# A change to a kernel

A Trainium2 kernel in raw Bass. Each change is traced through the code before it is run; then its result is given, and at the end why.

## The inputs

From the reference program:

~~~python
kernel_name = 'mk_gnn_ffn_d2_gnn_r8_5fb8da'
~~~

The reference program's inputs, by name, type and shape:

~~~text
x: float32 [6250, 256]
src: int32 [100000]
dst: int32 [100000]
L0_gnn_weight: float32 [256, 256]
L0_gnn_attn_l: float32 [4, 64]
L0_gnn_attn_r: float32 [4, 64]
L0_ffn_router_w1: float32 [256, 128]
L0_ffn_router_b1: float32 [128]
L0_ffn_router_w2: float32 [128, 6]
L0_ffn_router_b2: float32 [6]
L0_ffn_expert_w1: float32 [6, 256, 256]
L0_ffn_expert_b1: float32 [6, 256]
L0_ffn_expert_w2: float32 [6, 256, 256]
L0_ffn_expert_b2: float32 [6, 256]
L0_ffn_expert_w3: float32 [6, 256, 256]
L0_ffn_expert_b3: float32 [6, 256]
L1_gnn_W: float32 [256, 256]
L1_gnn_att_src: float32 [4, 64]
L1_gnn_att_dst: float32 [4, 64]
L1_gnn_bias: float32 [256]
L1_ffn_Wg: float32 [256, 8]
L1_ffn_bg: float32 [8]
L1_ffn_W1: float32 [8, 256, 1024]
L1_ffn_b1: float32 [8, 1024]
L1_ffn_W2: float32 [8, 1024, 256]
L1_ffn_b2: float32 [8, 256]
~~~

## The kernel

This version passes the check below. Parts that the changes do not touch are left out, as marked.

~~~python
import concourse.bass as bass
from concourse import mybir
from contextlib import ExitStack
F32 = mybir.dt.float32
I32 = mybir.dt.int32
F32R = mybir.dt.float32r
BF16 = mybir.dt.bfloat16
ALU = mybir.AluOpType
ACT = mybir.ActivationFunctionType
AX = mybir.AxisListType
P = 128
NODES, DIM = 6250, 256
EDGES = 100000
HEADS, CH = 4, 64
TILES = -(-NODES // P)
# ... lines 16 to 21 left out
MT = 256
SUB = MT // P
# ... lines 24 to 30 left out
AHEAD = 5
NT = (2 * NODES) // MT + E1 + 2
NT1 = NT + AHEAD + 1
# ... lines 34 to 55 left out
def freed(eng, sem, n):
    eng.wait_ge(sem, n + 1)
# ... lines 58 to 68 left out
def gnn_moe(nc, out, x, src, dst, L0_gnn_weight, L0_gnn_attn_l, L0_gnn_attn_r, L0_ffn_router_w1, L0_ffn_router_b1, L0_ffn_router_w2, L0_ffn_router_b2, L0_ffn_expert_w1, L0_ffn_expert_b1, L0_ffn_expert_w2, L0_ffn_expert_b2, L0_ffn_expert_w3, L0_ffn_expert_b3, L1_gnn_W, L1_gnn_att_src, L1_gnn_att_dst, L1_gnn_bias, L1_ffn_Wg, L1_ffn_bg, L1_ffn_W1, L1_ffn_b1, L1_ffn_W2, L1_ffn_b2):
    with ExitStack() as whole:
        K = Shared()
        K.nc = nc
        def tools(stack, tag):
            def sb(name, shape, dt=F32):
                return stack.enter_context(nc.sbuf_tensor(f"{tag}_{name}", shape, dt))
            def pb(name, shape, dt=F32):
                return stack.enter_context(nc.psum_tensor(f"{tag}_{name}", shape, dt))
# ... lines 78 to 81 left out
            def sem(name, software=False):
                if software:
                    return whole.enter_context(nc.semaphore(f"{tag}_{name}"))
# ... lines 85 to 88 left out
            return sb, pb, sem
# ... lines 90 to 92 left out
        K.banks, K.phase, K.used = ([], []), 0, []
        K.clear_last = clear_last
        K.tools = tools
        sb, pb, sem = tools(whole, "g")
        def dram(name, shape, dt=F32):
            return nc.dram_tensor(name, shape, dt, kind="Internal").ap()
        K.T0 = dram("xt_ar", [TILES * P, DIM + 4])
        K.AL = dram("al", [TILES * P, 4])
        K.T1 = dram("h_as", [TILES * P, DIM + 4])
        K.XS = dram("slot_rows", [DUMP + 2 * P, WIDE0])
        K.ROWS = dram("gate_rows", [NODEROWS + P, WIDE1])
        K.out = out
        K.YS = dram("expert_out", [2 * NODEROWS + 2 * MT, DIM])
        K.SRCP = dram("src_padded", [EDGES + SE], I32)
        K.DSTP = dram("dst_padded", [EDGES + SE])
        K.GR = dram("granule_range", [2, NGRAN])
        K.RP = dram("half_range", [2 * TILES, 2])
        K.RT = dram("tile_range", [TILES, 2])
        K.X = sb("x", [P, TILES, DIM])
        K.ident = sb("ident", [P, P])
        K.iota = sb("iota", [P, 512])
        K.token = sb("token", [P, TILES])
        K.pid = sb("pid", [P, 1])
        K.valid = sb("valid", [P, 1])
        K.valids = sb("valids", [P, TILES, 1])
        K.dump = sb("dump", [P, TILES, 2])
        K.vneg = sb("vneg", [P, 1])
        K.eps = sb("eps", [P, 1])
        K.tri = sb("tri", [P, P], BF16)
        K.ones = sb("ones", [P, P], BF16)
        K.onesf = sb("onesf", [P, max(TILES, NT1)])
        K.upto = sb("upto", [P, P], BF16)
        K.slot = sb("slot", [P, MT], BF16)
        K.half = sb("half", [2 * TILES, 3])
        K.PAIRS = sb("pairs", [P, E1, 2 * TILES], BF16)
        K.RANK0 = sb("first_rank", [P, NT1])
        K.SPAN = sb("tile_span", [2 * TILES, E1, 2])
        K.LOOK = sb("look", [2 * TILES, E1, P + 2], BF16)
        K.POS = sb("slot_of", [P, TILES, 2], I32)
        K.TE = sb("slot_tiles", [P, NT1, 3], I32)
        K.WT = sb("weight_of", [P, TILES, 2])
        K.PADS = sb("pads", [P, E1], I32)
        K.LAST = sb("last_pair", [P, 1], I32)
        K.ET = sb("edge_steps", [1, TILES, 3], I32)
        K.MV = sb("mean_var", [P, TILES, 2])
        K.AD = sb("as_ad", [P, TILES, 8])
        K.dstI = sb("dst_first", [P, TILES], I32)
        K.srcI = sb("src_first", [P, TILES], I32)
        K.rawA = sb("raw_first", [P, KC * H1])
        K.rawL = sb("raw_last", [P, (H1 // P) * DIM])
        K.BA = sb("bias_hidden", [P, E1 * (H1 // P)])
        K.BL = sb("bias_last", [P, E1, DIM])
        K.weights = {"e0": Weights(K, "e0", sem, E0, H0, (L0_ffn_expert_w1, L0_ffn_expert_b1), (L0_ffn_expert_w3, L0_ffn_expert_b3),
                                   (L0_ffn_expert_w2, L0_ffn_expert_b2)),
                     "e1": Weights(K, "e1", sem, E1, H1, (L1_ffn_W1, L1_ffn_b1), (L1_ffn_W2, L1_ffn_b2))}
        K.w0 = sb("project_first", [P, KC, DIM + 8])
        K.att0 = sb("attend_first", [P, 2, DIM])
        K.w0_in = sem("project_first_in", software=True)
        K.x_in = [sem(f"x_in{b}", software=True) for b in range(2)]
        K.index_in = sem("index_in", software=True)
        K.x, K.src, K.dst = x, src, dst
        first = (L0_gnn_weight, L0_gnn_attn_r, L0_gnn_attn_l)
        setup(K, src, dst, first)
        with ExitStack() as early:
            K.edges = EdgeRanges(K, lambda name, shape, dt=F32: early.enter_context(nc.sbuf_tensor(f"g_{name}", shape, dt)), sem)
            project(K, "a0", "load", gat_weights=first)
# ... lines 159 to 173 left out
def load_projection(sp, w, att, gat_weights, w_in):
    wd, first, second = gat_weights
    for k in range(KC):
        sp.dma_start(w[:, k, 0:DIM], wd[k * P:(k + 1) * P, :]).then_inc(w_in, 16)
    for n, a in enumerate((first, second)):
        sp.dma_start(att[:, n, :], a.rearrange("h c -> (h c)").partition_broadcast(P)).then_inc(w_in, 16)
def setup(K, src, dst, first):
    nc = K.nc
    with ExitStack() as stack:
        sb, pb, sem = K.tools(stack, "s")
# ... lines 184 to 194 left out
        with nc.Block() as block:
# ... lines 196 to 249 left out
            def _(sp):
                sp.dma_start(dload[:, :], dst.rearrange("(p e) -> p e", p=EROWS)).then_inc(dst_in, 16)
                load_projection(sp, K.w0, K.att0, first, K.w0_in)
# ... lines 253 to 269 left out
class EdgeRanges:
    def __init__(self, K, sb, sem):
        self.K = K
        self.late = sb("late", [2 * TILES, 1])
        self.first = sb("first", [2 * TILES, 1])
        self.last = sb("last", [2 * TILES, 1])
# ... lines 276 to 292 left out
        K = self.K
# ... lines 294 to 302 left out
        K = self.K
# ... lines 304 to 311 left out
    def halves(self, v, part):
        nc, K = self.K.nc, self.K
        lo, hi, idx, first, last, late, some, top = self.lo, self.hi, self.idx, self.first, self.last, self.late, self.some, self.top
        ch = Chain(v, self.step, (0, 6, 8, 10)[part])
        if part == 0:
            v.wait_ge(self.ranges_in, 64)
            ch.link(nc.vector.tensor_scalar(late[:, :], K.pid[0:2 * TILES, :], float(TILES), None, ALU.is_ge))
            ch.link(nc.vector.tensor_scalar(first[:, :], late[:, :], -float(TILES * P), None, ALU.mult))
            ch.link(nc.vector.scalar_tensor_tensor(first[:, :], K.pid[0:2 * TILES, :], float(P), first[:, :], ALU.mult, ALU.add))
            ch.link(nc.vector.tensor_scalar(last[:, :], first[:, :], float(P - 1), None, ALU.add))
            ch.link(nc.vector.tensor_scalar(hi[:, :], hi[:, :], first[:, 0:1], None, ALU.is_ge))
# ... lines 323 to 327 left out
        if part == 2:
            ch.link(nc.vector.scalar_tensor_tensor(hi[:, :], idx[:, :], 1.0, hi[:, :], ALU.add, ALU.mult))
            ch.link(nc.vector.tensor_reduce(first[:, :], lo[:, :], AX.X, ALU.min))
        if part == 3:
            ch.link(nc.vector.tensor_reduce(top[:, :], hi[:, :], AX.X, ALU.max))
            ch.link(nc.vector.tensor_scalar(late[:, :], late[:, :], float(NGRAN - HALF), None, ALU.mult))
            ch.link(nc.vector.tensor_tensor(self.part[:, 0:1], first[:, :], late[:, :], ALU.add))
# ... lines 335 to 338 left out
        nc, K = self.K.nc, self.K
# ... lines 340 to 351 left out
        nc, K = self.K.nc, self.K
# ... lines 353 to 359 left out
def project(K, tag, pre, gat_weights=None, router=None):
    nc = K.nc
    with ExitStack() as stack:
        sb, pb, sem = K.tools(stack, tag)
# ... lines 364 to 377 left out
        else:
# ... lines 379 to 382 left out
            Y = sb("Y", [P, TILES, wide])
            pad = sb("pad", [P, 2, SUB, wide])
# ... lines 385 to 392 left out
            before = sb("before", [P, E], BF16)
# ... lines 394 to 396 left out
            pr = pb("pr", [P, 512])
        if router:
# ... lines 399 to 401 left out
            pR = [pb(f"pR{n}", [P, 512]) for n in range(2)]
# ... lines 403 to 413 left out
        pT = [pb(f"pT{n}", [P, 512]) for n in range(2)]
        pO = [pb(f"pO{n}", [P, 512]) for n in range(2)]
# ... lines 416 to 450 left out
        if routed:
# ... lines 452 to 455 left out
            end = sb("end", [P, E])
# ... lines 457 to 463 left out
            final = sb("final", [P, 1])
        def tables(ch):
# ... lines 466 to 481 left out
            ch.link(V.tensor_tensor_scan(end[:, :], K.onesf[:, 0:E], nt[:, :], 0.0, ALU.mult, ALU.add))
            ch.mark(V.tensor_scalar(c2[:, 1:NT], K.iota[:, 1:NT], 2.0, end[:, E - 1:E], ALU.mult, ALU.is_lt))
            ch.mark(V.tensor_scalar(ended[:, :], end[:, :], end[:, E - 1:E], None, ALU.is_lt))
            ch.link(V.tensor_tensor(cj[:, :, :], end[:, :].rearrange("p (o e) -> p o e", o=1).to_broadcast([P, NT, E]),
                                    K.iota[:, 0:NT].rearrange("p (j o) -> p j o", o=1).to_broadcast([P, NT, E]), ALU.is_le))
            ch.mark(V.tensor_reduce(half[:, :], c2[:, 1:NT], AX.X, ALU.add))
            ch.mark(V.tensor_reduce(final[:, :], ended[:, :], AX.X, ALU.add))
# ... lines 489 to 491 left out
            ch.mark(V.tensor_scalar(te[:, :, 0], te[:, :, 0], final[:, 0:1], None, ALU.min))
# ... lines 493 to 512 left out
        def tiles(t, n):
            return slice(t, t + n) if isinstance(t, int) else bass.ds(t, n)
        with nc.Block() as block:
            @block.sync
            def _(sp):
                if pre == "load":
                    pass
                elif gat_weights:
# ... lines 521 to 536 left out
                if routed:
# ... lines 538 to 540 left out
                    for e, r0 in enumerate([*ends, E * CAP]):
                        at = slice(r0, r0 + MT) if e == E else bass.ds(r0, MT)
                        sp.dma_start(XS[at, :].rearrange("(s p) d -> p s d", p=P), pad[:, e % 2, :, :]).then_inc(padded, 16)
                    sp.wait_ge(padded, 16 * (E + 1))
                def store(i):
                    r0, half = i * (BODY * P), (i % 2) * BODY
                    if not isinstance(i, int):
                        r0, half = sp.snap(r0), sp.snap(half)
                        rows, part = bass.ds(r0, BODY * P), bass.ds(half, BODY)
# ... lines 550 to 552 left out
                    if not isinstance(i, int):
# ... lines 554 to 562 left out
                def free(i):
                    sp.wait_ge(o_ready, i * BODY + (BODY + 2) if isinstance(i, int) else sp.snap(i * BODY + (BODY + 2)))
# ... lines 565 to 620 left out
            def _(v):
# ... lines 622 to 632 left out
                if routed:
                    for e in range(2):
                        nc.vector.memset(pad[:, e, :, 0:TO], 0.0)
                    nc.vector.tensor_scalar(pad[:, :, :, TO].rearrange("p e s -> p (e s)"), K.token[:, 0:2 * SUB],
# ... lines 637 to 710 left out
                def place(i):
# ... lines 712 to 755 left out
                    if router and (not isinstance(i, int) or i > 0):
# ... lines 757 to 762 left out
                def trip(i):
                    if not isinstance(i, int) or i + 1 < TRIPS:
# ... lines 765 to 767 left out
                    if not isinstance(i, int) or i + 2 < TRIPS:
# ... lines 769 to 791 left out
            def _(act):
# ... lines 793 to 799 left out
                with act.Fori(0, TRIPS) as i:
                    t0 = i * BODY
                    half = act.snap((i % 2) * BODY) if gat_weights else None
                    def take(j):
                        if gat_weights:
# ... lines 805 to 809 left out
                            if pre != "load":
                                nc.scalar.activation(K.AD[:, bass.ds(t0 + j, 1), :].rearrange("p o d -> p (o d)"),
                                                     pO[j % 2][:, DIM:DIM + 8], ACT.Copy)
                            nc.scalar.activation(og[:, bass.ds(half + j, 1), :].rearrange("p o d -> p (o d)"), pO[j % 2][:, 0:NC], ACT.Copy).then_inc(o_ready, 1)
# ... lines 814 to 817 left out
                    for j in range(BODY):
# ... lines 819 to 824 left out
                        elif j and gat_weights:
# ... lines 826 to 833 left out
                    elif gat_weights:
# ... lines 835 to 839 left out
            def _(pe):
                def transpose(i, j):
                    pe.wait_ge(y_ready, i * BODY + j + 1)
                    freed(pe, yT_ready, i * BODY + max(0, j - 1))
                    for k in range(KC):
                        rows_of = (Y[:, tiles(i * BODY + j, 1), k * P:(k + 1) * P].rearrange("p o d -> p (o d)") if routed
                                   else yg[:, j, k * P:(k + 1) * P])
                        last = nc.tensor.transpose(pT[j % 2][:, k * P:(k + 1) * P], rows_of, K.ident[:, :])
                    last.then_inc(pT_ready, 1)
                def outputs(i, j, left, right, n):
                    if gat_weights:
                        freed(pe, o_ready, i * BODY + max(0, j - 1))
                    elif j == 0:
# ... lines 853 to 880 left out
                def trip(i):
                    for j in range(BODY + 2):
# ... lines 883 to 888 left out
                        if routed and j == 2 and (not isinstance(i, int) or i > 0):
# ... lines 890 to 906 left out
def gating(K, wg, bg):
    nc = K.nc
    with ExitStack() as stack:
        sb, pb, sem = K.tools(stack, "b1")
# ... lines 911 to 916 left out
        Y = sb("Y", [P, TILES, WIDE1])
# ... lines 918 to 937 left out
        end = sb("end", [P, E])
# ... lines 939 to 945 left out
        final = sb("final", [P, 1])
        pT = [pb(f"pT{n}", [P, 512]) for n in range(2)]
        pO = [pb(f"pO{n}", [P, 512]) for n in range(2)]
        pC = pb("pC", [P, E, P])
        pr = pb("pr", [P, 512])
        w_in = sem("w_in")
        x_out = sem("x_out")
# ... lines 953 to 971 left out
        with nc.Block() as block:
            @block.sync
            def _(sp):
# ... lines 975 to 978 left out
                sp.dma_start(K.out[0:full, :].rearrange("(t p) c -> p t c", p=P), K.X[:, 0:TILES - 1, :]).then_inc(x_out, 16)
                sp.dma_start(K.out[full:NODES, :], K.X[0:TAIL, TILES - 1, :]).then_inc(x_out, 16)
# ... lines 981 to 986 left out
                sp.wait_ge(x_out, 32)
# ... lines 988 to 993 left out
            def _(v):
# ... lines 995 to 1035 left out
                ch.mark(V.tensor_copy(K.LOOK[:, :, P:P + 1], K.half[:, 2:3].rearrange("p (o k) -> p o k", o=1).to_broadcast([2 * TILES, E, 1])))
# ... lines 1037 to 1061 left out
                ch.mark(V.scalar_tensor_tensor(K.LOOK[:, :, 0:P], pC[0:2 * TILES, :, :], K.half[:, 0:1],
# ... lines 1063 to 1070 left out
                ch.link(V.tensor_tensor_scan(end[:, :], K.onesf[:, 0:E], nt[:, :], 0.0, ALU.mult, ALU.add))
                ch.mark(V.tensor_scalar(c2[:, 1:NT], K.iota[:, 1:NT], 2.0, end[:, E - 1:E], ALU.mult, ALU.is_lt))
                ch.mark(V.tensor_scalar(ended[:, :], end[:, :], end[:, E - 1:E], None, ALU.is_lt))
                ch.link(V.tensor_tensor(cj[:, :, :], end[:, :].rearrange("p (o e) -> p o e", o=1).to_broadcast([P, NT1, E]),
                                        K.iota[:, 0:NT1].rearrange("p (j o) -> p j o", o=1).to_broadcast([P, NT1, E]), ALU.is_le))
                ch.mark(V.tensor_reduce(half[:, :], c2[:, 1:NT], AX.X, ALU.add))
                ch.mark(V.tensor_reduce(final[:, :], ended[:, :], AX.X, ALU.add))
                ch.link(V.tensor_reduce(te[:, :, 0:1], cj[:, :, :], AX.X, ALU.add))
                ch.mark(V.tensor_copy(K.LAST[:, :], half[:, :]))
                ch.mark(V.tensor_scalar(te[:, :, 0], te[:, :, 0], final[:, 0:1], None, ALU.min))
# ... lines 1081 to 1134 left out
class Weights:
    def __init__(self, K, tag, sem, E, H, first, last, middle=None):
        HC = H // P
        self.nc = K.nc
        rows = {"a": DIM, "l": H, "m": H}
        given = {"a": first, "l": last}
# ... lines 1141 to 1143 left out
        self.raw = {"a": K.rawA[:, 0:n].rearrange("p (k h) -> p k h", k=KC),
                    "l": K.rawL[:, 0:HC * DIM].rearrange("p (k d) -> p k d", k=HC)}
        self.bias = {"a": K.BA[:, 0:E * HC], "l": K.BL[:, 0:E, :]}
        if middle:
            self.raw["m"] = K.rawA[:, n:n + HC * H].rearrange("p (k h) -> p k h", k=HC)
            self.bias["m"] = K.BA[:, E * HC:2 * E * HC]
# ... lines 1150 to 1154 left out
    def load(self, gp, k, e):
        w, rows = self.of[k]
        if isinstance(e, int):
            at = slice(e * rows, (e + 1) * rows)
        else:
            row = self.nc.s_assert_within(gp.snap(e * rows), 0, w.shape[0] - rows, skip_runtime_bounds_check_because=
                                          "an expert's successor is loaded only where there is one")
            at = bass.ds(row, rows)
        gp.dma_start(self.raw[k], w[at, :].rearrange("(k p) h -> p k h", p=P)).then_inc(self.loaded[k], 16)
    def load_first(self, gp):
        for k in self.of:
            self.load(gp, k, 0)
    def load_biases(self, sp):
        for k, b in self.bias_of.items():
            if k == "l":
                sp.dma_start(self.bias[k], b.partition_broadcast(P)).then_inc(self.biases, 16)
            else:
                sp.dma_start(self.bias[k], b.rearrange("e (c p) -> p (e c)", p=P), allow_slow_non_contiguous=True).then_inc(self.biases, 16)
def experts(K, tag, E, H, func, deep):
    nc = K.nc
    HC = H // P
    D = 2 if deep else 1
    RING = 2 if deep else 4
    NP = 1 if deep else 2
    W = K.weights[tag]
    with ExitStack() as stack:
        sb, pb, sem = K.tools(stack, tag)
        def parts(name, shape):
            return [sb(f"{name}_{part}", shape, F32R) for part in ("high", "low")]
        WA = parts("WA", [P, KC, H])
        WM = parts("WM", [P, HC, H]) if deep else None
        WL = parts("WL", [P, HC, DIM])
        rawA, rawM, rawL = W.raw["a"], W.raw.get("m"), W.raw["l"]
        XS = K.XS
        xs = [sb(f"xs{b}", [P, SUB, WIDE0 if deep else WIDE1]) for b in range(2)]
        to_all = sb("to_all", [P, NT1, SUB], I32)
        share = sb("share", [P, NT1, SUB])
# ... lines 1192 to 1197 stand in the diff
        first_rows = [sb(f"first_rows{t}", [P, SUB], I32) for t in range(AHEAD)]
        rows_of = [sb(f"rows_of{b}", [P, SUB], I32) for b in range(2)]
        scaled = sb("scaled", [P, SUB, DIM])
        to = [sb(f"to{b}", [P, SUB], I32) for b in range(2)]
        xT = [parts(f"xT{b}", [P, KC, MT]) for b in range(2)]
        full = [sb(f"full{n}", [P, MT]) for n in range(4)]
        hT = [parts(f"hT{b}", [P, HC, MT]) for b in range(2)]
        mT = [parts(f"mT{b}", [P, HC, MT]) for b in range(2)] if deep else None
        ob = [sb(f"ob{b}", [P, SUB, DIM]) for b in range(2)]
        pX = [pb(f"pX{b}", [P, KC, MT]) for b in range(2)]
        pH = [pb(f"pH{n}", [P, 512]) for n in range(4)]
        pOs = pb("pO", [P, SUB, 512])
        pO = [pOs[:, n, :] for n in range(SUB)]
        pS = pOs[:, :, 256:256 + P + 1]
        wa_high, wa_split = sem("wa_high"), sem("wa_split")
        wm_high, wm_split = sem("wm_high"), sem("wm_split")
        wl_high, wl_split = sem("wl_high"), sem("wl_split")
        x_high = sem("x_high")
        x_in = [sem(f"x_in{b}", software=not deep) for b in range(2)]
        XIN = 16 if deep else 16 * SUB
        to_ready = sem("to_ready")
        pX_ready = sem("pX_ready")
        xT_ready = sem("xT_ready")
        tile_of_ready = sem("tile_of_ready")
        looked_up = sem("looked_up")
        search = sem("search")
        spanned = sem("spanned")
        rows_found = sem("rows_found")
        find_done = sem("find_done")
        scaled_ready = sem("scaled_ready")
        f_ready, fh_ready, fl_ready = sem("f_ready"), sem("fh_ready"), sem("fl_ready")
        m_ready, mh_ready, ml_ready = sem("m_ready"), sem("mh_ready"), sem("ml_ready")
        tile_done = sem("tile_done")
        o_ready = sem("o_ready")
        sent = [sem(f"sent{s}", software=True) for s in range(SUB)]
        passed = sem("passed")
        ob_free = sem("ob_free")
        def unit_done(eng, sem, g):
            eng.wait_ge(sem, g + 1 + RING)
        def slot_free(eng, sem, g):
            eng.wait_ge(sem, g + 1)
        def field(eng, t, c, top):
            at = slice(t, t + 1) if isinstance(t, int) else bass.ds(t, 1)
            return eng.value_load(K.TE[0:1, at, c:c + 1].rearrange("o a b -> o (a b)"), min_val=0, max_val=top)
        def expert(eng, t):
            return field(eng, t, 0, E - 1)
# ... lines 1244 to 1250 left out
        def blocks(w, p):
            n = HC // NP
            return w[:, p * n:(p + 1) * n, :]
        with nc.Block() as block:
            @block.gpsimd
            def _(gp):
                lift(gp, (wl_split, ob_free, ob_free))
                def landed(n):
                    for s in range(SUB):
                        gp.wait_ge(sent[s], n * 16)
                    gp.sem_inc(passed, 1)
                def scatter(t, b):
                    for s in range(SUB):
                        freed(gp, o_ready, t * SUB + (s + 1))
# ... lines 1265 to 1295 left out
                def trip(i, b):
# ... lines 1297 to 1299 left out
                    with begins(gp, t + 1):
                        e = expert(gp, t + 1)
# ... lines 1302 to 1307 left out
                    if deep:
                        with begins(gp, t + 2):
                            next_first(expert(gp, t + 2))
# ... lines 1311 to 1318 left out
                def gather(t, b, rows):
                    gp.wait_ge(rows_found, t + 1)
                    if not isinstance(t, int) or t >= 2:
                        freed(gp, to_ready, t - 1)
                    gp.sem_inc(passed, 1)
                    for s in range(SUB):
                        gp.indirect_dma_start(xs[b][:, s, :], None, K.ROWS, bass.IndirectOffsetOnAxis(ap=rows[:, s:s + 1], axis=0)).then_inc(x_in[b], 16)
                if not deep:
                    gather(0, 0, first_rows[0])
                    gather(1, 1, first_rows[1])
# ... lines 1329 to 1333 left out
                if deep:
                    with begins(gp, 1):
                        next_first(expert(gp, 1))
# ... lines 1337 to 1341 left out
                else:
                    for t in range(2, AHEAD):
                        gather(t, t % 2, first_rows[t])
                    with gp.Fori(0, last) as i:
                        for b in range(2):
                            trip(i, b)
                            gather(i * 2 + (b + AHEAD), (b + AHEAD) % 2, rows_of[(b + AHEAD) % 2])
                    trip(last, 0)
                    trip(last, 1)
                    for b in range(2):
                        gp.wait_ge(x_in[b], gp.snap(last * (16 * SUB) + (AHEAD + 1 - b) // 2 * (16 * SUB)))
# ... lines 1353 to 1355 left out
            def _(sp):
                def rows(i, b):
                    t = i * 2 + b
                    r0 = field(sp, t, 1, BLANK)
                    if not isinstance(i, int) or i > 0:
                        freed(sp, to_ready, t - 1)
                    sp.dma_start(xs[b][:, :, :], XS[bass.ds(r0, MT), :].rearrange("(s p) d -> p s d", p=P)).then_inc(x_in[b], 16)
                if deep:
# ... lines 1364 to 1367 left out
                        rows(i, 0)
                        rows(i, 1)
                    for b in range(D):
                        rows(last + 1, b)
                K.clear_last(sp)
            @block.tensor
            def _(pe):
                def product(out, left, right, start, stop):
                    nc.tensor.matmul(out, left[0], right[0], start=start, stop=False)
                    nc.tensor.matmul(out, left[0], right[1], start=False, stop=False)
                    return nc.tensor.matmul(out, left[1], right[0], start=False, stop=stop)
                def turn(t, q, b):
                    pe.wait_ge(x_in[b], q * XIN + XIN)
                    if not isinstance(t, int) or t >= 2:
                        freed(pe, xT_ready, t - 1)
                    for s in range(SUB):
                        for k in range(KC):
                            last = nc.tensor.transpose(pX[b][:, k, s * P:(s + 1) * P], xs[b][:, s, k * P:(k + 1) * P], K.ident[:, :])
                    last.then_inc(pX_ready, 1)
                def first(t, b, searches):
                    e = expert(pe, t)
                    freed(pe, xT_ready, t + 1)
                    for u in range(HC):
                        if u % (HC // NP) == 0:
                            freed(pe, wa_split, e * NP + (u // (HC // NP) + 1))
                        slot_free(pe, fh_ready, t * HC + u)
                        for k in range(KC):
                            last = product(pH[u % RING][:, 0:MT], [w[:, k, u * P:(u + 1) * P] for w in WA],
                                           [x[:, k, :] for x in xT[b]], k == 0, k == KC - 1)
                        last.then_inc(f_ready, 1)
                        for at, n in searches:
                            if u == at:
                                look_up(n, n % 2 if isinstance(n, int) else b)
                def middle(t, b):
                    e = expert(pe, t)
                    unit_done(pe, fl_ready, t * HC + (HC - 1))
                    freed(pe, wm_split, e + 1)
                    for u in range(HC):
                        slot_free(pe, mh_ready, t * HC + u)
                        for k in range(HC):
# ... lines 1408 to 1419 stand in the diff
                            freed(pe, wl_split, e * NP + (k // (HC // NP) + 1))
                        for s in range(SUB):
                            last = product(pO[s][:, 0:DIM], [a[:, k, s * P:(s + 1) * P] for a in act_in],
# ... lines 1423 to 1438 stand in the diff
                    searching = not deep and begin and begin != "last" and end
                    if begin:
                        early = [(2 * n + 1, n + 2) for n in range(AHEAD - 2)] if not deep and begin and not end else []
                        first(r + D, (b + D) % 2, [(HC // 2 - 1, r + AHEAD)] if searching else early)
                    if begin and begin != "last":
                        turn(r + (D + 2), i + (b + D + 2) // 2, (b + D) % 2)
# ... lines 1445 to 1451 stand in the diff
                    for t in range(2):
                        look_up(t, t % 2)
                turn(0, 0, 0)
                turn(1, 0, 1)
                if deep:
                    trip(-1, 0, True, False, False)
                trip(-1, 1, True, deep, False)
                with pe.Fori(0, last) as i:
                    trip(i, 0, True, deep, True)
                    trip(i, 1, True, deep, True)
                trip(last, 0, False if deep else "last", deep, True)
                trip(last, 1, False, False, True)
            @block.scalar
            def _(act):
                def highs(w, t, before, done):
                    e = 0 if isinstance(t, int) and t == 0 else expert(act, t)
                    act.wait_ge(W.loaded[w], e * 16 + 16)
                    raw, to, signal = (rawA, WA[0], wa_high) if w == "a" else (rawM, WM[0], wm_high)
                    if not isinstance(t, int) or t > 0:
                        freed(act, done, t * HC)
                    act.sem_inc(passed, 1)
                    for p in range(NP):
                        nc.scalar.activation(columns(to, p), columns(raw, p), ACT.Copy).then_inc(signal, 1)
                def units(t, b, to, bias, base, ready, h_done, l_done, used):
                    e = expert(act, t)
                    freed(act, *used)
                    for u in range(HC):
                        freed(act, ready, t * HC + (u + 1))
                        slot_free(act, l_done, t * HC + u)
                        at = bias[:, bass.ds(e * HC + u, 1)]
                        n = base + u % RING
                        nc.scalar.activation(full[n][:, :], pH[n][:, 0:MT], func, bias=at)
                        nc.scalar.activation(to[b][0][:, u, :], pH[n][:, 0:MT], func, bias=at).then_inc(h_done, 1)
                def x_highs(t, b):
                    freed(act, pX_ready, t + 1)
                    if not isinstance(t, int) or t >= 2:
                        freed(act, f_ready, (t - 1) * HC)
                    nc.scalar.activation(xT[b][0][:, :, :], pX[b][:, :, :], ACT.Copy).then_inc(x_high, 1)
                def scale(t):
                    at = slice(t, t + 1) if isinstance(t, int) else bass.ds(t, 1)
                    freed(act, o_ready, t * SUB)
                    freed(act, to_ready, t + 1)
                    freed(act, tile_done, t + 1)
                    for s in range(SUB):
                        nc.scalar.activation(scaled[:, s, :], pO[s][:, 0:DIM], ACT.Copy,
                                             scale=share[:, at, s:s + 1].rearrange("p o s -> p (o s)")).then_inc(scaled_ready, 1)
                def trip(i, b, begin, between, end):
                    r = i * 2 + b
                    if begin and begin != "last":
                        x_highs(r + (D + 1), (b + D + 1) % 2)
                    if begin:
                        t = r + D
                        used = (tile_done, t - 1) if not deep else (m_ready, (t - 1) * HC)
                        if isinstance(t, int):
                            used = (tile_done, 0)
                        units(t, (b + D) % 2, hT, W.bias["a"], 0, f_ready, fh_ready, fl_ready, used)
                    if begin and begin != "last":
                        with begins(act, r + (D + 1)):
                            highs("a", r + (D + 1), None, f_ready)
                    if between:
                        t = r + 1
                        used = (tile_done, 0) if isinstance(t, int) else (tile_done, t - 1)
                        units(t, (b + 1) % 2, mT, W.bias["m"], 2, m_ready, mh_ready, ml_ready, used)
                    if between and begin:
                        with begins(act, r + 2):
                            highs("m", r + 2, None, m_ready)
                    if end and not deep:
                        scale(r)
                act.sem_inc(fh_ready, RING)
                act.sem_inc(mh_ready, RING)
                lift(act, (scaled_ready,))
                act.wait_ge(W.biases, 16 * W.n_biases)
                highs("a", 0, None, f_ready)
                if deep:
                    highs("m", 0, None, m_ready)
                x_highs(0, 0)
                last = last_pair(act)
                if deep:
                    trip(-1, 0, True, False, False)
                trip(-1, 1, True, deep, False)
                with act.Fori(0, last) as i:
                    trip(i, 0, True, deep, True)
                    trip(i, 1, True, deep, True)
                trip(last, 0, False if deep else "last", deep, True)
                trip(last, 1, False, False, True)
            @block.vector
            def _(v):
                V = nc.vector
                def x_out(t, b):
                    v.wait_ge(x_high, t + 1)
                    V.tensor_tensor(xT[b][1][:, :, :], pX[b][:, :, :], xT[b][0][:, :, :], ALU.subtract).then_inc(xT_ready, 1)
                def lows(w, t):
                    e = 0 if isinstance(t, int) and t == 0 else expert(v, t)
                    raw, (high, low), high_done, split = (rawA, WA, wa_high, wa_split) if w == "a" else (rawM, WM, wm_high, wm_split)
                    for p in range(NP):
                        v.wait_ge(high_done, e * NP + (p + 1))
                        V.tensor_tensor(columns(low, p), columns(raw, p), columns(high, p), ALU.subtract).then_inc(split, 1)
                def units(t, b, to, base, h_done, l_done, searches=()):
                    for u in range(HC):
                        unit_done(v, h_done, t * HC + u)
                        V.tensor_tensor(to[b][1][:, u, :], full[base + u % RING][:, :], to[b][0][:, u, :], ALU.subtract).then_inc(l_done, 1)
                        for at, n in searches:
                            if u == at + 1:
                                find(n)
                                if isinstance(n, int):
                                    hand(n, first_rows[n])
                                    tile_spans(n + 1, (n + 1) % 2)
                def shares(t, b):
                    at = slice(t, t + 1) if isinstance(t, int) else bass.ds(t, 1)
                    freed(v, pX_ready, t + 1)
                    if deep:
                        V.tensor_copy(to_all[:, at, :].rearrange("p o s -> p (o s)"), xs[b][:, :, TO]).then_inc(to_ready, 1)
                        return
                    e = expert(v, t)
                    V.tensor_copy(share[:, at, :].rearrange("p o s -> p (o s)"),
                                  xs[b][:, :, bass.ds(DIM + e, 1)].rearrange("p s o -> p (s o)")).then_inc(to_ready, 1)
                def tile_spans(t, b):
                    at = slice(t, t + 1) if isinstance(t, int) else bass.ds(t, 1)
                    ch = Chain(v, spanned, t * 2)
                    e = expert(v, t)
# ... lines 1572 to 1577 stand in the diff
                    at = slice(t, t + 1) if isinstance(t, int) else bass.ds(t, 1)
                    ch = Chain(v, search, t * (SUB + 1))
                    v.wait_ge(looked_up, t + 1)
                    for s in range(SUB):
                        ch.mark(V.tensor_scalar(lower[:, s, :], pS[:, s, 0:P], K.RANK0[:, at], K.token[:, s:s + 1], ALU.subtract, ALU.is_le))
                    ch.settle()
                    ch.link(V.tensor_reduce(place[:, :].rearrange("p (s o) -> p s o", o=1), lower[:, :, :], AX.X, ALU.add))
                    V.scalar_tensor_tensor(found[:, :], pS[:, :, P], float(NODEROWS), place[:, :], ALU.add, ALU.add).then_inc(find_done, 1)
                    v.wait_ge(find_done, t + 1)
                def hand(t, rows):
                    at = slice(t, t + 1) if isinstance(t, int) else bass.ds(t, 1)
                    V.tensor_scalar(to_all[:, at, :].rearrange("p o s -> p (o s)"), found[:, :], float(NODEROWS), None, ALU.min)
                    V.tensor_scalar(rows[:, :], found[:, :], float(NODEROWS), None, ALU.min).then_inc(rows_found, 1)
                def o_out(t, b):
                    e = expert(v, t)
                    v.wait_ge(ob_free, t + 1)
                    freed(v, to_ready, t + 1)
                    if not deep:
                        v.wait_ge(rows_found, t + 1)
                    V.tensor_copy(to[b][:, :], to_all[:, bass.ds(t, 1), :].rearrange("p o s -> p (o s)"))
                    if deep:
                        freed(v, tile_done, t + 1)
                    for s in range(SUB):
                        if deep:
                            V.tensor_tensor(ob[b][:, s, :], pO[s][:, 0:DIM], W.bias["l"][:, bass.ds(e, 1), :].rearrange("p o d -> p (o d)"),
                                            ALU.add).then_inc(o_ready, 1)
                            continue
                        freed(v, scaled_ready, t * SUB + (s + 1))
                        V.scalar_tensor_tensor(ob[b][:, s, :], W.bias["l"][:, bass.ds(e, 1), :].rearrange("p o d -> p (o d)"),
                                               share[:, bass.ds(t, 1), s:s + 1].rearrange("p o s -> p (o s)"), scaled[:, s, :],
                                               ALU.mult, ALU.add).then_inc(o_ready, 1)
                def trip(i, b, begin, between, end):
                    r = i * 2 + b
                    searching = not deep and begin and begin != "last" and end
                    if begin and begin != "last":
                        x_out(r + (D + 1), (b + D + 1) % 2)
                    if begin:
                        early = [(2 * n + 1, n + 2) for n in range(AHEAD - 2)] if not deep and not end else []
                        units(r + D, (b + D) % 2, hT, 0, fh_ready, fl_ready, [(HC // 2 - 1, r + AHEAD)] if searching else early)
                    if begin and begin != "last":
                        shares(r + (D + 2), (b + D) % 2)
                    if searching:
                        hand(r + AHEAD, rows_of[(b + AHEAD) % 2])
                    if begin and begin != "last":
                        with begins(v, r + (D + 1)):
                            lows("a", r + (D + 1))
                    if between:
                        units(r + 1, (b + 1) % 2, mT, 2, mh_ready, ml_ready)
                    if between and begin:
                        with begins(v, r + 2):
                            lows("m", r + 2)
                    if end:
                        o_out(r, b)
                    if searching:
                        tile_spans(r + (AHEAD + 1), (b + AHEAD + 1) % 2)
                lift(v, (wa_split, wm_split, xT_ready, to_ready, o_ready))
                v.sem_inc(fl_ready, RING)
                v.sem_inc(ml_ready, RING)
                if not deep:
                    tile_spans(0, 0)
                    for t in range(2):
                        tile_spans(t + 1, (t + 1) % 2)
                        find(t)
                        hand(t, first_rows[t])
                v.wait_ge(W.biases, 16 * W.n_biases)
                lows("a", 0)
                if deep:
                    lows("m", 0)
                x_out(0, 0)
                shares(0, 0)
                shares(1, 1)
                last = last_pair(v)
                if deep:
                    trip(-1, 0, True, False, False)
                trip(-1, 1, True, deep, False)
                with v.Fori(0, last) as i:
                    trip(i, 0, True, deep, True)
                    trip(i, 1, True, deep, True)
                trip(last, 0, False if deep else "last", deep, True)
                trip(last, 1, False, False, True)
def attention(K, bias_in):
    nc = K.nc
    J = range(len(CHUNKS))
    with ExitStack() as stack:
        sb, pb, sem = K.tools(stack, "at")
        gm = sb("gm", [P, HEADS])
        gt = sb("gt", [P, HEADS])
        top = sb("top", [HEADS, 1])
        each = sb("each", [HEADS, HEADS])
        allones = sb("allones", [HEADS, P])
        adm = sb("adm", [P, TILES, 8])
        exs = sb("exs", [P, TILES, HEADS])
        pm = sem("pm")
        gm_ready = sem("gm_ready")
        gm_turned = sem("gm_turned")
# ... lines 1673 to 1689 left out
        pAd = [pb(f"pAd{j}", [P, 512]) for j in J]
        pAgg = pb("pAgg", [P, 512])
        pIds = pb("pIds", [P, 512])
        TI = pIds[:, 0:P]
        pEx = [pIds[:, P + j * 64:P + (j + 1) * 64] for j in J]
        pTr = [pb(f"pTr{h}", [P, 512]) for h in range(2)]
# ... lines 1696 to 1720 left out
        def tile_steps(eng, t):
            at = slice(t, t + 1) if isinstance(t, int) else bass.ds(t, 1)
# ... lines 1723 to 1725 left out
        with nc.Block() as block:
            @block.sync
            def _(sp):
                sp.dma_start(bias[:, :], bias_in.partition_broadcast(P)).then_inc(bias_ld, 16)
                with sp.Fori(0, TILES) as t:
                    n, s0 = tile_steps(sp, t)
                    base = sp.value_load(K.ET[0:1, bass.ds(t, 1), 0:1].rearrange("o a b -> o (a b)"), min_val=0, max_val=EDGES - GRAN)
# ... lines 1733 to 1736 left out
                    sp.dma_start(own[:, bass.ds(place, 1), :].rearrange("p o c -> p (o c)"), K.T1[bass.ds(r0, P), :]).then_inc(own_in, 16)
                    with sp.Fori(0, n) as g:
# ... lines 1739 to 1745 left out
                        sp.dma_start(edge_src[:, bass.ds(slot, 1), :].rearrange("p o c -> p (o c)"),
                                     K.SRCP[bass.ds(e0, SE)].rearrange("(p c) -> p c", p=P)).then_inc(src_in, 16)
                        sp.wait_ge(onehots[NJ - 1], s + 1)
                        sp.sem_inc(passed, 1)
                        sp.dma_start(edge_dst[:, bass.ds(slot, 1), :].rearrange("p o c -> p (o c)"),
                                     K.DSTP[bass.ds(e0, SE)].rearrange("(p c) -> p c", p=P)).then_inc(dst_in, 16)
# ... lines 1752 to 1761 left out
                sp.dma_start(edge_src[:, bass.ds(slot, 1), :].rearrange("p o c -> p (o c)"),
# ... lines 1763 to 1777 left out
            def _(v):
                V = nc.vector
                def one_hots(s, j):
# ... lines 1781 to 1785 left out
                    at = edge_dst[:, bass.ds(slot, 1), OFFS[j]:OFFS[j] + c].rearrange("p o c -> p (o c)")
# ... lines 1787 to 1819 left out
                def finalize(ch, t):
# ... lines 1821 to 1826 left out
                    Xt = K.X[:, bass.ds(t, 1), :].rearrange("p o d -> p (o d)")
# ... lines 1828 to 1832 left out
                    ch.mark(V.tensor_copy(K.MV[:, bass.ds(t, 1), :].rearrange("p o k -> p (o k)"), mean_var[:, :]))
# ... lines 1834 to 1854 left out
                def tile(t, before):
# ... lines 1856 to 1858 left out
                    V.tensor_copy(cur[:, :], adm[:, bass.ds(t, 1), :].rearrange("p o k -> p (o k)")).then_inc(cur_ready, 1)
                    ch.settle()
                    first_group(ch, s0)
                    if not isinstance(t, int):
                        absorb(s0)
                        finalize(ch, t - 1)
                    own_t = own[:, bass.ds(t % DEPTH if isinstance(t, int) else v.snap(t % DEPTH), 1), 0:DIM].rearrange("p o c -> p (o c)")
                    ex_t = exs[:, bass.ds(t, 1), :].rearrange("p o h -> p (o h)")
# ... lines 1867 to 1873 left out
                    assert ch.n == START + STEP + (0 if isinstance(t, int) else END)
# ... lines 1875 to 1897 left out
            def _(act):
# ... lines 1899 to 1908 left out
                def keep_sources(s, j):
                    slot = act.snap(s % DEPTH) if not isinstance(s, int) else s % DEPTH
                    act.wait_ge(src_in, s * 16 + 16)
                    act.sem_inc(passed, 1)
                    nc.scalar.activation(idx[j][:, :], edge_src[:, bass.ds(slot, 1), OFFS[j]:OFFS[j] + CHUNKS[j]].rearrange("p o c -> p (o c)"),
# ... lines 1914 to 1992 left out
~~~

## The check

Each version is built for the chip and then run in the instruction-level simulator with its race detector on. The run must end, and the outputs must be finite and agree with the reference within bounds. A version can fail by a data race, a semaphore race, a deadlock, NaN or inf, wrong values, a read of memory that it has not written, or a refusal by the build. The simulator fills memory that was never written with NaN and refuses most reads of bytes that still belong to an earlier tile.

## Change 1, to the kernel above

~~~diff
--- before.py
+++ after.py
@@ -1192,6 +1192,7 @@
         limits = sb("limits", [2 * TILES, 2])
         reached = sb("reached", [2 * TILES, MT], BF16)
         tile_of = [sb(f"tile_of{b}", [2 * TILES, MT], BF16) for b in range(2)]
+        look = [sb(f"look{b}", [2 * TILES, P + 1], BF16) for b in range(2)]
         lower = sb("lower", [P, SUB, P])
         place = sb("place", [P, SUB])
         found = sb("found", [P, SUB])
@@ -1408,12 +1409,10 @@
                             last = product(pH[2 + u][:, 0:MT], [w[:, k, u * P:(u + 1) * P] for w in WM],
                                            [h[:, k, :] for h in hT[b]], k == 0, k == HC - 1)
                         last.then_inc(m_ready, 1)
-                def final(t, b, searching):
+                def final(t, b):
                     e = expert(pe, t)
                     act_in = (mT if deep else hT)[b]
                     unit_done(pe, ml_ready if deep else fl_ready, t * HC + (HC - 1))
-                    if searching:
-                        pe.wait_ge(find_done, t + (AHEAD + 1))
                     freed(pe, o_ready if deep else scaled_ready, t * SUB)
                     for k in range(HC):
                         if k % (HC // NP) == 0:
@@ -1423,16 +1422,10 @@
                                            [w[:, k, :] for w in WL], k == 0, k == HC - 1)
                     last.then_inc(tile_done, 1)
                 def look_up(t, b):
-                    e = expert(pe, t)
                     pe.wait_ge(tile_of_ready, t + 1)
-                    if not isinstance(t, int):
-                        pe.wait_ge(find_done, t)
-                        freed(pe, scaled_ready, (t - AHEAD) * SUB)
-                    elif t > 0:
-                        pe.wait_ge(find_done, t)
                     for s in range(SUB):
                         last = nc.tensor.matmul(pS[:, s, :], tile_of[b][:, s * P:(s + 1) * P],
-                                                K.LOOK[:, bass.ds(e, 1), 0:P + 1].rearrange("p o n -> p (o n)"), start=True, stop=True)
+                                                look[b][:, :], start=True, stop=True)
                     last.then_inc(looked_up, 1)
                 def trip(i, b, begin, between, end):
                     r = i * 2 + b
@@ -1445,7 +1438,7 @@
                     if between:
                         middle(r + 1, (b + 1) % 2)
                     if end:
-                        final(r, b, searching)
+                        final(r, b)
                 lift(pe, (pX_ready, f_ready, m_ready, tile_done))
                 last = last_pair(pe)
                 if not deep:
@@ -1572,6 +1565,7 @@
                     ch.link(V.tensor_scalar(limits[:, :], K.SPAN[:, bass.ds(e, 1), :].rearrange("p o k -> p (o k)"),
                                             K.RANK0[0:2 * TILES, at], None, ALU.subtract))
                     ch.link(V.tensor_scalar(reached[:, :], K.slot[0:2 * TILES, :], limits[:, 0:1], None, ALU.is_ge))
+                    V.tensor_copy(look[b][:, :], K.LOOK[:, bass.ds(e, 1), 0:P + 1].rearrange("p o n -> p (o n)"))
                     V.scalar_tensor_tensor(tile_of[b][:, :], K.slot[0:2 * TILES, :], limits[:, 1:2], reached[:, :], ALU.is_lt, ALU.mult).then_inc(tile_of_ready, 1)
                     v.wait_ge(tile_of_ready, t + 1)
                 def find(t):
~~~

### Trace

1. The diff, hunk by hunk.
 - Allocation: `look0`, `look1`, SBUF, `[2 * TILES, P + 1]` BF16, i.e. [98, 129] with TILES = 49. The line sits outside any `deep` test, so both `experts` calls get it.
 - `final` loses its `searching` argument and `pe.wait_ge(find_done, t + (AHEAD + 1))`.
 - `look_up` loses `e`, the `find_done, t` waits for t > 0, and `freed(pe, scaled_ready, (t - AHEAD) * SUB)`. Its moving operand changes from a slice of `K.LOOK` to `look[b][:, :]`.
 - The call becomes `final(r, b)`.
 - `tile_spans` gains a VectorE `tensor_copy` from `K.LOOK[:, e, 0:129]` into `look[b]`, before the instruction that increments `tile_of_ready`.

2. Space and legality of the new operand. Two buffers of 129 * 2 = 258 bytes per partition come to 516 bytes before padding; the growth is small and the left-out allocations prevent a total. The matmul has a stationary operand `tile_of[b][:, s*P:(s+1)*P]` of [98, 128] and a moving one of [98, 129], both BF16 and both starting at partition 0. The output is 129 fp32 columns at 256..384 of one 512-column bank. The copy is SBUF to SBUF, [98, 129] on both sides. Nothing is refused here.

3. Is `look[b]` written before it is read? `tile_spans(t, b)` runs the copy and then `scalar_tensor_tensor(tile_of[b]...).then_inc(tile_of_ready, 1)`. PE waits `tile_of_ready, t + 1`. The copy has no increment of its own, so the question is whether the later increment covers it. The Trainium skill's VectorE page says that the next operation does not start until the pipe empties, but calls that a start gap and not a data-visibility fence, and it describes exceptions for unheld instructions. That page alone does not settle the cover for another engine. The copy carries 129 elements, and the following operation streams 256 from the same queue, so its last write is well behind. This point stays a minor doubt.

4. Is `look[b]` overwritten while PE still reads it? The next writer of slot b is `tile_spans(t + 2)`. On VectorE that follows `find(t)`, which begins with `v.wait_ge(looked_up, t + 1)`, and `looked_up` is incremented by the last matmul of `look_up(t)`. In the preamble the order is spans 0, spans 1, find 0, spans 2, find 1: spans 2 follows find 0. In the early part each `find(n)` precedes `tile_spans(n + 1)`, so find(2) is done before spans 4. In the loop, spans(r + 6) follows find(r + 5). Two slots suffice; that wait closes it.

5. The removed waits guarded pS, which has no second buffer. `pS = pOs[:, :, 256:256 + P + 1]` is one region per s, in two banks, used for every t. Writers are the matmuls of `look_up(t)`. Readers are in `find(t)`: `tensor_scalar(lower[:, s, :], pS[:, s, 0:P], ...)` for s = 0, 1, and then `scalar_tensor_tensor(found, pS[:, :, P], ...).then_inc(find_done, 1)`. The question is whether `tile_of_ready >= t + 1` alone puts `look_up(t)` after `find(t - 1)`.

6. The preamble, not deep. VectorE runs `tile_spans(0, 0)`, then for t = 0 `tile_spans(1, 1)`, `find(0)`, `hand(0)`, then for t = 1 `tile_spans(2, 0)`, `find(1)`, `hand(1)`. PE runs `look_up(0, 0)`, `look_up(1, 1)`, `turn(0, 0, 0)`, `turn(1, 0, 1)`.
 - `tile_of_ready` becomes 1: PE issues two matmuls into pS[0], pS[1]; `looked_up` becomes 1.
 - `tile_of_ready` becomes 2 at the end of spans 1. VectorE passes its own wait and enters `find(0)`, whose wait `looked_up >= 1` is met.
 - PE's `look_up(1)` has only `tile_of_ready >= 2`, met at that same moment. Previously it also needed `find_done >= 1`.
 So PE writes pS[:, s, 0:129] for tile 1 while VectorE reads the same columns for tile 0. No semaphore from `find(0)` reaches PE before these writes. If `look_up(0)` is slow, PE still goes straight into `look_up(1)` after it. The read and the write are unordered on every schedule.

7. Could another wait on PE cover it? Before `look_up(1)` PE passes only `lift`, `last_pair(pe)` and `look_up(0)`. `lift` is shown only by its calls, and it names `pX_ready, f_ready, m_ready, tile_done`, semaphores that PE increments. `last_pair` precedes `look_up(0)`, so it cannot order PE behind `find(0)`, which itself needs `looked_up` from `look_up(0)`. The suspicion stands.

8. Does `look_up(2)` repeat the fault? It comes at u = 1 of `first(0, ...)`, after `freed(pe, xT_ready, 1)`. VectorE raises that in `x_out(0, 0)`, after find(1), so it is ordered. `look_up(3)` waits `tile_of_ready >= 4` from spans 3, which follows find(2); ordered too. In the loop, `look_up(r + 6)` needs spans(r + 6), after find(r + 5). The same-byte overlap is thus confined to look_up(1) against find(0).

9. Loop, `final(r)`. Trip r on PE runs `first(r + 1)` with `look_up(r + 5)` at u = HC // 2 - 1, then `turn`, then `final(r)` into columns 0..255 of the same banks. VectorE runs `find(r + 5)` after its unit u = HC // 2. The remaining waits of `final` are `fl_ready` for tile r, from the previous trip; `scaled_ready` for tile r - 1; and `wl_split`. None of these is tied by the printed lines to find(r + 5). PE's later units wait on `fh_ready` with RING 4, which lags. So a PE write and a VectorE read can meet in one bank. The Trainium skill's PSUM page says that two engines in one bank and quadrant collide even at disjoint columns.

10. Loop, `look_up(r + 5)` against ScalarE's `scale(r - 1)`, which reads pO. ScalarE does `units(r)` and then `scale(r - 1)`. PE's unit 3 of tile r + 1 needs only the last `fh_ready` of tile r, raised before that scale. The removed `scaled_ready` wait was the direct order, so this is a second possible bank conflict.

11. Hang check: only waits were dropped, and each remaining one has its incrementer as before. Nothing new blocks.

12. Ranking. The overlap of step 6 comes first in time and no schedule orders it: PE rewrites pS for tile 1 while `find(0)` reads tile 0. The bank conflicts of steps 9 and 10 come later. Wrong row numbers could follow, but the unordered access is met before any output is compared. The forecast is a data race on pS.

Verdict before the run: it fails with a data race (chance of passing: 4 in 100).

### Result

The version failed with a data race.

~~~text
PsumBankConflict: PSUM bank conflict (core 0): DVE READ(e1_pO) and the earlier PE WRITE(e1_pO) both use PSUM bank 6, partitions 0-31, and nothing orders them: the earlier instruction is PE instruction #5543 and engine DVE is only synchronized with PE instructions through #5542.
Prior Instruction I-9015 :  PE Matmult wait:S[phase0_10]>=2 out=[dt.float32@e1_pO_set+256:[[1024, 128], [1, 129]]] in=[dt.bfloat16@e1_look1_set:[[129, 98], [1, 129]], dt.bfloat16@e1_tile_of1_set:[[256, 98], [1, 128]]] start_tensor_calc=True stop_tensor_calc=True tile_size=(128, 128) tile_position=(0, 0) 
Current Instruction I-10526 : DVE TensorScalarPtr wait:S[phase0_11]>=1 out=[dt.float32@e1_lower_set:[[256, 128], [1, 128]]] in=[dt.float32@e1_pO_set+256:[[1024, 128], [1, 128]], dt.float32@g_first_rank_set:[[64, 128], [1, 1]], dt.float32@g_token_set:[[49, 128], [1, 1]]] op0=AluOpType.subtract reverse0=False op1=AluOpType.is_le reverse1=False apply_transpose=False is_tensor_scalar_addr=False is_scalar_tensor_tensor=False is_tensor_tensor_scan=False negate_second_output=False  update:S[phase0_12]++1
~~~

## Trying a fix

Step 6 found it: PE #5543 is `look_up(1)` writing `e1_pO` columns 256..384, with `e1_look1` and `S[phase0_10]>=2`, against `find(0)` at `S[phase0_11]>=1`. The deleted `find_done` wait supplied that order. Steps 9 and 10 name two more lost orders in the loop, restored too.

~~~diff
--- before.py
+++ after.py
@@ -1410,8 +1410,10 @@
                                            [h[:, k, :] for h in hT[b]], k == 0, k == HC - 1)
                         last.then_inc(m_ready, 1)
-                def final(t, b):
+                def final(t, b, searching):
                     e = expert(pe, t)
                     act_in = (mT if deep else hT)[b]
                     unit_done(pe, ml_ready if deep else fl_ready, t * HC + (HC - 1))
+                    if searching:
+                        pe.wait_ge(find_done, t + (AHEAD + 1))
                     freed(pe, o_ready if deep else scaled_ready, t * SUB)
                     for k in range(HC):
@@ -1424,4 +1426,8 @@
                 def look_up(t, b):
                     pe.wait_ge(tile_of_ready, t + 1)
+                    if not isinstance(t, int):
+                        freed(pe, scaled_ready, (t - AHEAD) * SUB)
+                    elif t > 0:
+                        pe.wait_ge(find_done, t)
                     for s in range(SUB):
                         last = nc.tensor.matmul(pS[:, s, :], tile_of[b][:, s * P:(s + 1) * P],
@@ -1439,5 +1445,5 @@
                         middle(r + 1, (b + 1) % 2)
                     if end:
-                        final(r, b)
+                        final(r, b, searching)
                 lift(pe, (pX_ready, f_ready, m_ready, tile_done))
                 last = last_pair(pe)
~~~

The waits put `look_up(1)` behind `find(0)`, loop look-ups behind the previous `scale`, and `final(r)` behind `find(r + 5)`. In the loop `tile_of_ready` already implies `find_done >= t`, so that wait stays out. Each restored count was met before the change, so no deadlock is expected. `look0` and `look1` stay, with PE reading no expert number there. The remaining risk is the copy without its own increment, a pattern `hand` and ScalarE's `full` already use. Chance of passing: 92 in 100.

The patched version passed the check.

The run confirms that the message is gone; the patched version was not run on a chip. "Steps 9 and 10 name two more lost orders" is wrong for step 10: the restored `scaled_ready` wait is redundant. In `look_up`, `find_done` matters for t = 1. The patch cures the fault, keeps `look`, and keeps `final(r)` from overlapping `find(r + 5)`, which reads the same two banks. No run tested the wait in `final` alone.

## Why change 1 failed

The change gave `look` two slots, but `pS`, the output, still has one for every t. The wait for its last reader protected it in the preamble: `find_done` is raised by the last instruction of `find(0)` that reads `pS`.

The deciding rule comes from the message, and the Trainium skill's PSUM page agrees: a TensorE write and a VectorE read in one bank and quadrant need ordering. That page reports a collision error and wrong data when the two overlap, so a run on a chip can go wrong.

The trace in hindsight. Steps 5 to 7 decided it, and step 6 named the exact pair. Step 10 is false: `look_up(r + 5)` still waits on `tile_of_ready` from `tile_spans(r + 5)`, which VectorE issues after `o_out(r - 1)` has waited on `scaled_ready` for both parts of `scale(r - 1)`, so that pair stays ordered. Step 12 repeats the error where it counts a bank conflict from step 10.

The figures recount: 2 * 258 = 516 bytes, 256..384 is 129 columns, and `look_up(2)` is ordered by `xT_ready`.

Step 9 depends on how many units HC gives the second layer, which is left out; "unit 3" in step 10 assumes HC = 8. The runs do not settle step 9: the first stopped at the preamble pair, and the patched version had the wait back in `final`.

Step 3's doubt about the copy without its own increment drew no message in the patched version either; the simulator does not settle it for a chip.

To carry over. When operands become double-buffered and waits are dropped with that, check that the matmul's PSUM output is double-buffered too; if not, the wait for the last access to its bank by another engine must stay wherever no other chain of waits orders the pair, as for `look_up(1)` in the preamble here.
